# A change to a kernel

A Trainium2 kernel in Tile. Each change is traced through the code before it is run; then its result is given, and at the end why.

## The inputs

From the reference program:

~~~python
kernel_name = 'mk_perceiver_d2_seqx_r4_ae4c87'
~~~

The reference program's inputs, by name, type and shape:

~~~text
x: float32 [32, 64, 256]
ctx_1024: float32 [32, 256, 256]
mask_1x1xSxS2_ik1: int32 [1, 1, 64, 256]
L0_xattn_ln1_g: float32 [256]
L0_xattn_ln1_b: float32 [256]
L0_xattn_ln2_g: float32 [256]
L0_xattn_ln2_b: float32 [256]
L0_xattn_Wq: float32 [256, 1024]
L0_xattn_Wkv: float32 [256, 2048]
L0_xattn_Wo: float32 [1024, 256]
L0_attn_Wq: float32 [256, 256]
L0_attn_bq: float32 [256]
L0_attn_Wk: float32 [256, 256]
L0_attn_bk: float32 [256]
L0_attn_Wv: float32 [256, 256]
L0_attn_bv: float32 [256]
L0_attn_gamma: float32 [256]
L0_attn_beta: float32 [256]
L0_ffn_w_gate: int32 [768, 256]
L0_ffn_w_up: int32 [768, 256]
L0_ffn_w_down: int32 [256, 768]
L1_xattn_Wq: float32 [256, 256]
L1_xattn_bq: float32 [256]
L1_xattn_Wk: float32 [256, 256]
L1_xattn_bk: float32 [256]
L1_xattn_Wv: float32 [256, 256]
L1_xattn_bv: float32 [256]
L1_xattn_Wo: float32 [256, 256]
L1_xattn_bo: float32 [256]
L1_attn_ln_w: float32 [256]
L1_attn_ln_b: float32 [256]
L1_attn_Wi: float32 [64, 256]
L1_attn_bi: float32 [64]
L1_attn_Wf: float32 [64, 256]
L1_attn_bf: float32 [64]
L1_attn_Wz: float32 [64, 256]
L1_attn_bz: float32 [64]
L1_attn_Wo: float32 [64, 256]
L1_attn_bo: float32 [64]
L1_attn_Wp: float32 [256, 64]
L1_attn_bp: float32 [256]
L1_ffn_Wr: float32 [256, 8]
L1_ffn_br: float32 [8]
L1_ffn_W1: float32 [8, 256, 1024]
L1_ffn_b1: float32 [8, 1024]
L1_ffn_W2: float32 [8, 1024, 256]
L1_ffn_b2: float32 [8, 256]
~~~

## The kernel

This version passes the check below. Parts that the changes do not touch are left out, as marked.

~~~python
from contextlib import ExitStack
import concourse.bass as bass
import concourse.tile as tile
from concourse import mybir
from concourse.masks import make_identity
from concourse._compat import with_exitstack
F32 = mybir.dt.float32
I32 = mybir.dt.int32
AF = mybir.ActivationFunctionType
ALU = mybir.AluOpType
AX = mybir.AxisListType
P = 128
B, S, D = 32, 64, 256
S2 = 256
NT = B * S
NTILE = NT // P
KD = D // P
EPS = 1e-5
PP = {}
for _n, _w in (
    ("ln1_g", 2), ("ln1_b", 2), ("ln2_g", 2), ("ln2_b", 2), ("a_bq", 2), ("x_bq", 2), ("x_bk", 2),
    ("s_lnw", 2), ("s_lnb", 2), ("s_bi", 1), ("s_bf", 1), ("s_bz", 1), ("s_bo", 1), ("b1", 64),
):
    PP[_n] = (sum(w for _, w in PP.values()), _w)
NPP = sum(w for _, w in PP.values())
ROWS = {}
# ... lines 27 to 30 left out
NROWS = sum(w for _, w in ROWS.values())
@with_exitstack
def kernel_body(ctx: ExitStack, tc: tile.TileContext, d: dict, out: bass.AP):
    nc = tc.nc
    const = ctx.enter_context(tc.tile_pool(name="const", bufs=1))
    small = ctx.enter_context(tc.tile_pool(name="small", bufs=2))
# ... lines 37 to 39 left out
    def ps(tag, shape, name):
        return psum_now[0].tile(shape, F32, tag=tag, bufs=n_bufs[tag], name=name)
    def ps_mm(shape, name):
        return ps("mm", shape, name)
    def ps_s(shape, name):
        return ps("s", shape, name)
    def ps_pt(shape, name):
        return ps("pt", shape, name)
    def ps_o(shape, name):
        return ps("o", shape, name)
    turn = [0]
    def evac(o, i):
        turn[0] += 1
        if turn[0] % 2:
            nc.scalar.copy(o, i)
        else:
            nc.vector.tensor_copy(o, i)
    x = []
    for t in range(NTILE):
        xt = const.tile([P, D], F32, tag=f"x{t}", name=f"x{t}")
        nc.sync.dma_start(out=xt, in_=d["x"][t * P : (t + 1) * P, :])
        x.append(xt)
    pp = const.tile([P, NPP], F32, tag="pp", name="pp")
    nc.scalar.dma_start(out=pp, in_=d["pp"])
    rows = const.tile([P, NROWS], F32, tag="rows", name="rows")
    nc.gpsimd.dma_start(out=rows, in_=d["rows"].to_broadcast([P, NROWS]))
    def ppv(name, j=0):
        at = PP[name][0] + j
        return pp[:, at : at + 1]
    def row(name):
        at, w = ROWS[name]
        return rows[:, at : at + w]
    ident = const.tile([P, P], F32, tag="ident", name="ident")
    make_identity(nc, ident)
    headind = const.tile([P, 8], F32, tag="headind", name="headind")
    bd = const.tile([P, P], F32, tag="bd", name="bd")
    for t_, pat in ((headind, [[-16, 8]]), (bd, [[-16, 8], [0, 16]])):
# ... lines 77 to 84 left out
    hm = const.tile([P, 2], F32, tag="hm", name="hm")
    nc.vector.tensor_reduce(hm, headind.rearrange("p (j i) -> p i j", i=2), AX.X, ALU.add)
    nc.vector.tensor_scalar(hm, hm, -0.25, None, ALU.mult)
    mhalf = const.tile([P, 16], F32, tag="mhalf", name="mhalf")
    nc.gpsimd.memset(mhalf, -0.5)
    def ln_stats(srcs, name):
        n = len(srcs)
        st = small.tile([P, n, 6], F32, tag=f"st{n}", name=f"st_{name}")
        mv = small.tile([P, n, 2], F32, tag=f"mv{n}", name=f"mv_{name}")
# ... lines 94 to 96 left out
        ve = small.tile([P, n], F32, tag=f"ve{n}", name=f"ve_{name}")
        nc.vector.tensor_scalar(ve, mv[:, :, 1], EPS, None, ALU.add)
        r = small.tile([P, n], F32, tag=f"r{n}", name=f"r_{name}")
        nc.gpsimd.tensor_tensor(r, ve, mhalf[:, 0:n], ALU.pow)
        t_ = small.tile([P, n], F32, tag=f"t{n}", name=f"t_{name}")
# ... lines 102 to 105 left out
        return mv, r
    def ln_apply(o, src, mv, r, i):
        nc.vector.tensor_scalar(o, src, mv[:, i, 0:1], r[:, i : i + 1], ALU.subtract, ALU.mult)
    def transposed(dst, srcs, name, g=None, b=None):
        n = len(srcs)
        for kd in range(KD):
            pst = ps_pt([P, n * P], f"tr_{name}_{kd}")
            for i, s_ in enumerate(srcs):
                nc.tensor.transpose(pst[:, i * P : (i + 1) * P], s_[:, kd * P : (kd + 1) * P], ident)
            if g is None:
                evac(dst[:, kd, :], pst)
            else:
                nc.vector.tensor_scalar(dst[:, kd, :], pst, ppv(g, kd), ppv(b, kd), ALU.mult, ALU.add)
    def load(name, shape, src, pool, eng=None, dt=F32):
        t_ = pool.tile(shape, dt, tag=name, name=name)
        (eng or nc.sync).dma_start(out=t_, in_=src)
        return t_
    G = 4
    SK = S2 + S
    a_wq = load("a_wq", [P, KD, D], d["a_wq"].rearrange("(k p) n -> p k n", p=P), const, nc.gpsimd)
    a_wkv = load("a_wkv", [P, KD, 2 * D], d["a_wkv"].rearrange("(k p) n -> p k n", p=P), const, nc.gpsimd)
    with ExitStack() as s1:
        w = s1.enter_context(tc.tile_pool(name="s1w", bufs=1))
        p2 = s1.enter_context(tc.tile_pool(name="s1p2", bufs=2))
        p3 = s1.enter_context(tc.tile_pool(name="s1p3", bufs=3))
        psum_now[0] = s1.enter_context(tc.tile_pool(name="s1ps", bufs=1, space=bass.MemoryType.PSUM))
        n_bufs.update(mm=2, s=2, pt=2, u=2)
        wq = w.tile([P, KD, 1024], F32, tag="wq", name="wq")
        nc.scalar.dma_start(out=wq, in_=d["l0x_wq"].rearrange("(k p) n -> p k n", p=P))
        wk = w.tile([P, KD, 1024], F32, tag="wk", name="wk")
        nc.scalar.dma_start(out=wk, in_=d["l0x_wkv"][:, 0:1024].rearrange("(k p) n -> p k n", p=P))
        wv = w.tile([P, KD, 1024], F32, tag="wv", name="wv")
        nc.scalar.dma_start(out=wv, in_=d["l0x_wkv"][:, 1024:2048].rearrange("(k p) n -> p k n", p=P))
        wo = w.tile([P, 8, D], F32, tag="wo", name="wo")
        nc.gpsimd.dma_start(out=wo, in_=d["l0x_wo"].rearrange("(k p) n -> p k n", p=P))
        gb = w.tile([P, 4, KD, P], F32, tag="gb", name="gb")
        for n, name in enumerate(("ln1_g", "ln1_b", "ln2_g", "ln2_b")):
            pst = ps_pt([P, KD, P], f"gbp{n}")
            for kd in range(KD):
                col = p2.tile([P, P], F32, tag="gbcol", name=f"gbcol{n}_{kd}")
                nc.vector.tensor_copy(col, ppv(name, kd).to_broadcast([P, P]))
                nc.tensor.transpose(pst[:, kd, :], col, ident)
            evac(gb[:, n], pst)
        def affine(ap, n, width):
            for k, op in ((n, ALU.mult), (n + 1, ALU.add)):
                r_ = gb[:, k].rearrange("p k f -> p (k f)").unsqueeze(1).to_broadcast([P, width, D])
                nc.gpsimd.tensor_tensor(ap, ap, r_, op)
        wkT = w.tile([P, 8, D], F32, tag="wkT", name="wkT")
# ... lines 154 to 160 left out
        for g in range(B // G):
            mv, r = ln_stats(x[2 * g : 2 * g + 2], f"x0_{g}")
            la = p2.tile([P, 2, D], F32, tag="la", name=f"la{g}")
# ... lines 164 to 169 left out
            ls = p2.tile([P, 2, D], F32, tag="ls", name=f"ls{g}")
            nc.sync.dma_start(out=ls[0:64], in_=la[64:128])
            nc.sync.dma_start(out=ls[64:128], in_=la[0:64])
            lt = p2.tile([P, KD, G * S], F32, tag="latT", name=f"latT{g}")
            transposed(lt, [la[:, i, :] for i in range(2)], f"lat{g}")
            q = w.tile([P, 8, G * S], F32, tag="q", name=f"q{g}")
# ... lines 176 to 187 left out
            qk = w.tile([P, KD, G, 8, 2, S], F32, tag="qk", name=f"qk{g}")
# ... lines 189 to 198 left out
            for bp in range(2):
                t = 2 * g + bp
                cx = p2.tile([P, 4, D], F32, tag="cx", name=f"cx{t}")
# ... lines 202 to 211 left out
                uT = w.tile([P, KD, 8, 2, 2, S], F32, tag="uT", name=f"uT{t}")
                for b2 in range(2):
                    nm = f"{t}_{b2}"
                    cT = p2.tile([P, KD, SK + S], F32, tag="cT", name=f"cT{nm}")
# ... lines 216 to 220 left out
                    prs = [p3.tile([P, 2 * SK], F32, tag="pr", name=f"pr{nm}_{jp}", bufs=5) for jp in range(4)]
                    pT = [[], []]
                    for jj in range(2):
                        k0 = 0 if jj else S
                        pTp = [ps_pt([P, 4, P], f"pTp{nm}_{jj}_{n}") for n in range(2)]
                        for jp in range(4):
# ... lines 227 to 236 left out
                            nmax = p3.tile([P, 1], F32, tag="nmax", name=f"nmax{nm}_{j}", bufs=4)
                            nc.vector.tensor_reduce(nmax, sc, AX.X, ALU.max, negate=True)
                            sm = p3.tile([P, 1], F32, tag="sm", name=f"sm{nm}_{j}", bufs=4)
# ... lines 240 to 246 left out
                        for n in range(2):
                            pT_ = p2.tile([P, 4, P], F32, tag=f"pT{jj}{n}", name=f"pT{nm}_{jj}_{n}")
# ... lines 249 to 253 left out
                    pl = p2.tile([P, 4, P], F32, tag="pl", name=f"pl{nm}")
# ... lines 255 to 271 left out
                oT = p2.tile([P, 8, P], F32, tag="oT", name=f"oT{t}")
# ... lines 273 to 291 left out
    psum_now[0] = psum_scope.enter_context(tc.tile_pool(name="psum", bufs=1, space=bass.MemoryType.PSUM))
    n_bufs.clear()
    n_bufs.update(mm=3, s=2, pt=2, o=1)
    lw = ctx.enter_context(tc.tile_pool(name="lw", bufs=1))
    mw = ctx.enter_context(tc.tile_pool(name="mw", bufs=2))
    f_w = {}
    for name, c, n_ in (("f_wg", KD, 768), ("f_wu", KD, 768), ("f_wd", 6, D)):
        f_w[name] = lw.tile([P, c, n_], F32, tag=name, name=name)
# ... lines 300 to 302 left out
    x_wo = lw.tile([P, 2, D], F32, tag="x_wo", name="x_wo")
# ... lines 304 to 312 left out
    m_b2 = load("m_b2", [8, D], d["m_b2"], lw)
    def load_expert(e):
        w1 = mw.tile([P, KD, 1024], F32, tag="w1", name=f"w1_{e}")
        nc.sync.dma_start(out=w1, in_=d["m_w1"][e].rearrange("(k p) n -> p k n", p=P))
        w2 = mw.tile([P, 8, D], F32, tag="w2", name=f"w2_{e}")
        nc.sync.dma_start(out=w2, in_=d["m_w2"][e].rearrange("(k p) n -> p k n", p=P))
        return w1, w2
    def normed(pool, g, name):
        src = x[4 * g : 4 * g + 4]
        mv, r = ln_stats(src, f"{name}{g}")
        xn = []
        for i in range(4):
            n_ = pool.tile([P, D], F32, tag=f"xn{i}", name=f"xn_{name}{g}_{i}")
            ln_apply(n_, src[i], mv, r, i)
            xn.append(n_)
        return xn
    with ExitStack() as s2:
        p1 = s2.enter_context(tc.tile_pool(name="s2p1", bufs=1))
        p2 = s2.enter_context(tc.tile_pool(name="s2p2", bufs=2))
        p3 = s2.enter_context(tc.tile_pool(name="s2p3", bufs=3))
# ... lines 333 to 338 left out
        for g in range(4):
            xn = normed(p2, g, "la")
            xT = p2.tile([P, KD, 512], F32, tag="xT", name=f"xT_la{g}")
            transposed(xT, xn, f"la{g}")
            qT = p2.tile([P, KD, 512], F32, tag="qT", name=f"qT{g}")
# ... lines 344 to 351 left out
            for t in range(4):
# ... lines 353 to 357 left out
                k_ = p3.tile([P, D], F32, tag="lak", name=f"lak{nm}")
                nc.vector.tensor_tensor(k_, pkv[:, 0:D], row("a_bk"), ALU.add)
                nc.scalar.activation(k_, k_, AF.Relu)
                v_ = p3.tile([P, 2, P + 1], F32, tag="lav", name=f"lav{nm}")
# ... lines 362 to 369 left out
                for i in range(2):
# ... lines 371 to 376 left out
                    kvb = p3.tile([P, 2, P + 8], F32, tag="kvb", name=f"kvb{nm}_{i}")
# ... lines 378 to 386 left out
                    for c in range(2):
                        nc.tensor.matmul(
# ... lines 389 to 391 left out
                            start=True,
                            stop=True,
                        )
                den = p3.tile([P, 2, 8], F32, tag="laden", name=f"laden{nm}")
                nc.vector.tensor_scalar(den, pc[:, :, P : P + 8], 1e-6, None, ALU.max)
                nc.vector.reciprocal(den, den)
                y = p2.tile([P, D], F32, tag=f"y{t}", name=f"y{nm}")
                for c in range(2):
                    nc.vector.tensor_tensor(
                        y[:, c * P : (c + 1) * P].rearrange("p (h e) -> p h e", h=8),
                        pc[:, c, 0:P].rearrange("p (h e) -> p h e", h=8),
                        den[:, c, :].unsqueeze(2).to_broadcast([P, 8, 16]),
                        ALU.mult,
                    )
                nc.gpsimd.tensor_tensor(y, y, xn[t], ALU.add)
                ys.append(y)
            mv, r = ln_stats(ys, f"lay{g}")
            for t in range(4):
                y = ys[t]
                ln_apply(y, y, mv, r, t)
                nc.gpsimd.tensor_tensor(y, y, row("gamma"), ALU.mult)
                nc.gpsimd.tensor_tensor(y, y, row("beta"), ALU.add)
                nc.vector.tensor_tensor(x[4 * g + t], x[4 * g + t], y, ALU.add)
        for g in range(4):
            xn = normed(p2, g, "ff")
            xT = p2.tile([P, KD, 512], F32, tag="xT", name=f"xT_ff{g}")
            transposed(xT, xn, f"ff{g}")
            hT = p2.tile([P, 6, 512], F32, tag="ffh", name=f"ffh{g}")
            for f in range(6):
                pg = ps_mm([P, 512], f"ffg{g}_{f}")
                pu = ps_s([P, 512], f"ffu{g}_{f}")
                for dst, wt in ((pg, f_w["f_wg"]), (pu, f_w["f_wu"])):
                    for kd in range(KD):
                        nc.tensor.matmul(
                            dst, wt[:, kd, f * P : (f + 1) * P], xT[:, kd, :], start=(kd == 0), stop=(kd == KD - 1)
                        )
                sg = p3.tile([P, 512], F32, tag="sg", name=f"sg{g}_{f}")
                nc.scalar.activation(sg, pg, AF.Silu)
                nc.vector.tensor_tensor(hT[:, f, :], pu, sg, ALU.mult)
            for t in range(4):
                pd = ps_mm([P, D], f"ffd{g}_{t}")
                for f in range(6):
                    nc.tensor.matmul(
                        pd, hT[:, f, t * P : (t + 1) * P], f_w["f_wd"][:, f, :], start=(f == 0), stop=(f == 5)
                    )
                nc.vector.tensor_tensor(x[4 * g + t], pd, x[4 * g + t], ALU.add)
    psum_scope.close()
    with ExitStack() as s4:
        p1 = s4.enter_context(tc.tile_pool(name="s4p1", bufs=1))
        p2 = s4.enter_context(tc.tile_pool(name="s4p2", bufs=2))
        p3 = s4.enter_context(tc.tile_pool(name="s4p3", bufs=3))
        psum_now[0] = s4.enter_context(tc.tile_pool(name="s4ps", bufs=1, space=bass.MemoryType.PSUM))
        n_bufs.update(mm=1, s=4, pt=2, o=1)
        mi = p1.tile([P, S2], I32, tag="mi", name="mi")
        for i in range(2):
            nc.sync.dma_start(out=mi[64 * i : 64 * i + 64, :], in_=d["mask"])
        mb = p1.tile([P, S2], F32, tag="mb", name="mb")
        nc.vector.tensor_scalar(mb, mi, 0.0, 1e20, ALU.is_equal, ALU.mult)
        hsel = p1.tile([P, 2, 16], F32, tag="hsel", name="hsel")
# ... lines 451 to 453 left out
        vb = p1.tile([P, 2], F32, tag="vb", name="vb")
        vd = p1.tile([P, 2, P], F32, tag="vd", name="vd")
        nc.vector.tensor_tensor(
            vd,
            row("x_bv").rearrange("p (c f) -> p c f", c=2),
            ident.unsqueeze(1).to_broadcast([P, 2, P]),
            ALU.mult,
        )
        nc.vector.tensor_reduce(vb, vd, AX.X, ALU.add)
        for g in range(4):
            xn = normed(p2, g, "xa")
            xT = p2.tile([P, KD, 512], F32, tag="xT", name=f"xT_xa{g}")
            transposed(xT, xn, f"xa{g}")
            q = p2.tile([P, 2, 8, 2, S], F32, tag="q", name=f"xq{g}")
            for c in range(2):
                pq = ps_mm([P, 512], f"xaq{g}_{c}")
                for kd in range(KD):
                    nc.tensor.matmul(
                        pq, x_wq[:, kd, c * P : (c + 1) * P], xT[:, kd, :], start=(kd == 0), stop=(kd == KD - 1)
                    )
                for i in range(2):
                    nc.vector.tensor_scalar(
                        q[:, c, :, i, :],
                        pq.rearrange("p (b s) -> p b s", b=8),
                        ppv("x_bq", c),
                        hm[:, i : i + 1],
                        ALU.add,
                        ALU.mult,
                    )
            for bp in range(4):
                t = 4 * g + bp
                cT = p2.tile([P, KD, 512], F32, tag="xcT", name=f"xcT{t}")
                nc.sync.dma_start(out=cT, in_=d["ctxT"][t])
                kT = p2.tile([P, 2, 512], F32, tag="xkT", name=f"xkT{t}")
                for c in range(2):
                    pk = ps_mm([P, 512], f"xak{t}_{c}")
                    for kd in range(KD):
                        nc.tensor.matmul(
                            pk, x_wk[:, kd, c * P : (c + 1) * P], cT[:, kd, :], start=(kd == 0), stop=(kd == KD - 1)
                        )
                    nc.scalar.activation(kT[:, c, :], pk, AF.Identity, bias=ppv("x_bk", c))
                v = p2.tile([P, 2, 2, D], F32, tag="xv", name=f"xv{t}")
                for b2 in range(2):
                    pv = ps_mm([P, 2, D], f"xav{t}_{b2}")
                    for kc in range(2):
                        c0 = b2 * S2 + kc * P
# ... lines 500 to 508 left out
                oT = p2.tile([P, 2, 2, S], F32, tag="xoT", name=f"xoT{t}")
                for c in range(2):
                    nm = f"{t}_{c}"
                    scs = [ps_s([P, 2, S2], f"xsc{nm}_{j}") for j in range(4)]
                    for b2 in range(2):
                        for j in range(4):
                            r_ = slice(32 * j, 32 * j + 32)
                            nc.tensor.matmul(
                                scs[j][:, b2, :],
                                q[r_, c, 2 * bp + b2].rearrange("p i s -> p (i s)"),
                                kT[r_, c, b2 * S2 : (b2 + 1) * S2],
                                start=True,
                                stop=True,
                                tile_position=(32 * j, 0),
                            )
                    sm = p3.tile([P, 2, 4], F32, tag="xsm", name=f"xsm{nm}")
                    pr = p2.tile([P, 2, 4, S2], F32, tag="xpr", name=f"xpr{nm}")
                    for j in range(4):
                        for b2 in range(2):
                            ne = p3.tile([P, S2], F32, tag="xne", name=f"xne{nm}_{j}_{b2}")
                            nmax = p3.tile([P, 1], F32, tag="xnm", name=f"xnm{nm}_{j}_{b2}")
                            nc.vector.tensor_tensor_reduce(
                                ne, scs[j][:, b2, :], mb, 1.0, 3.0e38, ALU.add, ALU.min, nmax
                            )
                            nc.scalar.activation(
                                pr[:, b2, j, :], ne, AF.Exp, bias=nmax, scale=-1.0, accum_out=sm[:, b2, j : j + 1]
                            )
                    nc.vector.reciprocal(sm, sm)
                    ra = p3.tile([P, 2, 4, 32], F32, tag="xra", name=f"xra{nm}")
                    for b2 in range(2):
                        nc.vector.tensor_tensor(
                            ra[:, b2],
                            sm[:, b2].unsqueeze(2).to_broadcast([P, 4, 32]),
                            hsel.rearrange("p i e -> p (i e)").unsqueeze(1).to_broadcast([P, 4, 32]),
                            ALU.mult,
                        )
                    pR = ps_mm([P, 2, P], f"xrT{nm}")
                    for b2 in range(2):
                        nc.tensor.matmul(
                            pR[:, b2, :], ra[:, b2].rearrange("p j e -> p (j e)"), ident, start=True, stop=True
                        )
                    rT = p3.tile([P, 2, P], F32, tag="xrT", name=f"xrTs{nm}")
                    nc.scalar.copy(rT, pR)
                    po = ps_o([P, 2, P], f"xpo{nm}")
                    for b2 in range(2):
                        pTs = []
                        for kc in range(2):
                            pT_ps = ps_pt([P, 4, P], f"xpTp{nm}_{b2}_{kc}")
                            for j in range(4):
                                nc.tensor.transpose(
                                    pT_ps[:, j, :], pr[:, b2, j, kc * P : (kc + 1) * P], ident
                                )
                            pT = p3.tile([P, 4, P], F32, tag="xpT", name=f"xpT{nm}_{b2}_{kc}", bufs=4)
                            evac(pT, pT_ps)
                            pTs.append(pT)
                        for kc in range(2):
                            for j in range(4):
# ... lines 566 to 572 left out
                    om = p3.tile([P, 2, 2, S], F32, tag="xom", name=f"xom{nm}")
# ... lines 574 to 578 left out
                    )
                nc.gpsimd.tensor_tensor(x[t], x[t], row("x_bo"), ALU.add)
                pw = ps_mm([P, D], f"xpw{t}")
                for c in range(2):
                    nc.tensor.matmul(
# ... lines 584 to 586 left out
    psum_late = ctx.enter_context(tc.tile_pool(name="psum2", bufs=1, space=bass.MemoryType.PSUM))
    psum_now[0] = psum_late
    n_bufs.update(mm=3, s=2, pt=2, o=1)
    NB = B // 2
    with ExitStack() as s5:
        p1 = s5.enter_context(tc.tile_pool(name="s5p1", bufs=1))
        p2 = s5.enter_context(tc.tile_pool(name="s5p2", bufs=2))
        xTs = []
        for g in range(4):
            xn = normed(p2, g, "sl")
            mv, r = ln_stats(xn, f"sl2_{g}")
            for i in range(4):
                ln_apply(xn[i], xn[i], mv, r, i)
            xT = p1.tile([P, KD, 512], F32, tag=f"slT{g}", name=f"slT{g}")
            transposed(xT, xn, f"sl{g}", "s_lnw", "s_lnb")
            xTs.append(xT)
        def gate_tile(name):
            return p1.tile([P, NB, S + 1], F32, tag=name, name=name)
        li, lf, m, fs, iz, c_ = (gate_tile(n) for n in ("g_li", "g_lf", "g_m", "g_fs", "g_iz", "g_c"))
        z = p1.tile([P, NB, S], F32, tag="g_z", name="g_z")
        o = p1.tile([P, NB, S], F32, tag="g_o", name="g_o")
        tmp = p1.tile([P, NB, S], F32, tag="g_tmp", name="g_tmp")
        for t_, val in ((li, 0.0), (lf, -1e30), (fs, 0.0), (iz, 0.0)):
            nc.vector.memset(t_[:, :, 0:1], val)
        for n, bias in enumerate(("s_bi", "s_bf", "s_bz", "s_bo")):
            for gg in range(2):
                pg = ps_mm([P, 512], f"slg{n}_{gg}")
                for hh in range(2):
                    for kd in range(KD):
                        nc.tensor.matmul(
                            pg[64 * hh : 64 * hh + 64, :],
                            s_w[:, kd, 64 * n : 64 * n + 64],
                            xTs[2 * hh + gg][:, kd, :],
                            start=(kd == 0),
                            stop=(kd == KD - 1),
                        )
                pgv = pg.rearrange("p (b s) -> p b s", b=8)
                bs = slice(8 * gg, 8 * gg + 8)
                if n < 2:
                    dst = (li, lf)[n][:, bs, 1:]
                    nc.vector.tensor_scalar(dst, pgv, ppv(bias), -20.0, ALU.add, ALU.max)
                    nc.vector.tensor_scalar(dst, dst, 20.0, None, ALU.min)
                else:
                    nc.scalar.activation((z, o)[n - 2][:, bs, :], pgv, (AF.Tanh, AF.Sigmoid)[n - 2], bias=ppv(bias))
        def flat(t_):
            return t_.rearrange("p b s -> p (b s)")
        nc.vector.tensor_tensor_scan(flat(m), flat(lf), flat(li), 0.0, ALU.add, ALU.max)
        nc.vector.tensor_tensor(tmp, m[:, :, 0:S], lf[:, :, 1:], ALU.add)
        nc.vector.tensor_tensor(tmp, tmp, m[:, :, 1:], ALU.subtract)
        nc.scalar.activation(fs[:, :, 1:], tmp, AF.Exp)
        tmp2 = p1.tile([P, NB, S], F32, tag="g_tmp2", name="g_tmp2")
        nc.gpsimd.tensor_tensor(tmp2, li[:, :, 1:], m[:, :, 1:], ALU.subtract)
        nc.scalar.activation(tmp2, tmp2, AF.Exp)
        nc.vector.tensor_tensor(iz[:, :, 1:], tmp2, z, ALU.mult)
        nc.vector.tensor_tensor_scan(flat(c_), flat(fs), flat(iz), 0.0, ALU.mult, ALU.add)
        hT = p1.tile([P, NB, S], F32, tag="g_h", name="g_h")
        nc.scalar.activation(hT, c_[:, :, 1:], AF.Tanh)
        nc.vector.tensor_tensor(hT, hT, o, ALU.mult)
        for t in range(NTILE):
            hh, bb = divmod(2 * t, NB)
            r_ = slice(64 * hh, 64 * hh + 64)
            nc.gpsimd.tensor_tensor(x[t], x[t], row("s_bp"), ALU.add)
            pw = ps_mm([P, D], f"slp{t}")
            nc.tensor.matmul(
                pw, hT[r_, bb : bb + 2, :].rearrange("p b s -> p (b s)"), s_wp[r_, :], start=True, stop=True
            )
            nc.vector.tensor_tensor(x[t], pw, x[t], ALU.add)
    E = 8
    with ExitStack() as s6:
        p1 = s6.enter_context(tc.tile_pool(name="s6p1", bufs=1))
        p2 = s6.enter_context(tc.tile_pool(name="s6p2", bufs=2))
        xTs = []
        lg = ps_o([P, NTILE, E], "lg")
        for g in range(4):
            xn = normed(p2, g, "me")
            xT = p1.tile([P, KD, 512], F32, tag=f"meT{g}", name=f"meT{g}")
            transposed(xT, xn, f"me{g}")
            xTs.append(xT)
            for t in range(4):
                for kd in range(KD):
                    nc.tensor.matmul(
                        lg[:, 4 * g + t, :],
                        xT[:, kd, t * P : (t + 1) * P],
                        m_wr[:, kd, :],
                        start=(kd == 0),
                        stop=(kd == KD - 1),
                    )
        def te(name):
            return p1.tile([P, NTILE, E], F32, tag=name, name=name)
        def t1(name):
            return p1.tile([P, NTILE, 1], F32, tag=name, name=name)
        def spread(t_):
            return t_.to_broadcast([P, NTILE, E])
        xs, df, pw_ = te("xs"), te("df"), te("pw")
        lo, dm, tau, flo, fm = t1("lo"), t1("dm"), t1("tau"), t1("flo"), t1("fm")
        nc.vector.tensor_tensor(xs, lg, row("br").unsqueeze(1).to_broadcast([P, NTILE, E]), ALU.add)
        nc.vector.tensor_scalar(xs, xs, 0.5, None, ALU.mult)
        nc.vector.tensor_reduce(fm, xs, AX.X, ALU.max)
        nc.vector.tensor_scalar(lo, fm, -1.0, None, ALU.add)
        nc.vector.tensor_scalar(dm, fm, -((1.0 / E) ** 0.5), None, ALU.add)
        nc.vector.tensor_tensor(dm, dm, lo, ALU.subtract)
        def mass(at, dst):
            nc.vector.tensor_tensor(df, xs, spread(at), ALU.subtract)
            nc.vector.scalar_tensor_tensor(pw_, df, 0.0, df, ALU.max, ALU.mult)
            nc.vector.tensor_reduce(dst, pw_, AX.X, ALU.add)
        mass(lo, flo)
        nc.vector.tensor_scalar(flo, flo, -1.0, None, ALU.add)
        for _ in range(25):
            nc.vector.tensor_scalar(dm, dm, 0.5, None, ALU.mult)
            nc.vector.tensor_tensor(tau, lo, dm, ALU.add)
            mass(tau, fm)
            nc.vector.scalar_tensor_tensor(fm, fm, -1.0, flo, ALU.add, ALU.mult)
            nc.vector.scalar_tensor_tensor(fm, fm, 0.0, dm, ALU.is_ge, ALU.mult)
            nc.vector.tensor_tensor(lo, lo, fm, ALU.add)
        mass(tau, fm)
        nc.vector.reciprocal(fm, fm)
        nc.vector.tensor_tensor(pw_, pw_, spread(fm), ALU.mult)
        gate = te("gate")
        nc.vector.scalar_tensor_tensor(gate, pw_, 1e-9, pw_, ALU.is_gt, ALU.mult)
        for e in range(E):
            w1, w2 = load_expert(e)
            for g in range(4):
                hT = p2.tile([P, 8, 512], F32, tag="meh", name=f"meh{e}_{g}")
                for f in range(8):
                    ph = ps_mm([P, 512], f"meph{e}_{g}_{f}")
                    for kd in range(KD):
                        nc.tensor.matmul(
                            ph, w1[:, kd, f * P : (f + 1) * P], xTs[g][:, kd, :], start=(kd == 0), stop=(kd == KD - 1)
                        )
                    nc.scalar.activation(hT[:, f, :], ph, AF.Relu, bias=ppv("b1", e * 8 + f))
                for t in range(4):
                    t16 = 4 * g + t
                    if e == 0:
                        pgt = ps_pt([E, P], f"pgt{t16}")
                        nc.tensor.matmul(pgt, gate[:, t16, :], ident, start=True, stop=True)
                        gT = p2.tile([E, P], F32, tag="gT", name=f"gT{t16}")
                        nc.vector.tensor_copy(gT, pgt)
                        pb = ps_pt([P, D], f"pb{t16}")
                        nc.tensor.matmul(pb, gT, m_b2, start=True, stop=True)
                        nc.vector.tensor_tensor(x[t16], pb, x[t16], ALU.add)
                    py = ps_s([P, D], f"mepy{e}_{t16}")
                    for f in range(8):
                        nc.tensor.matmul(
                            py, hT[:, f, t * P : (t + 1) * P], w2[:, f, :], start=(f == 0), stop=(f == 7)
                        )
                    nc.vector.scalar_tensor_tensor(
                        x[t16], py, gate[:, t16, e : e + 1], x[t16], ALU.mult, ALU.add
                    )
                    if e == E - 1:
                        nc.sync.dma_start(out=out[t16 * P : (t16 + 1) * P, :], in_=x[t16])
def _laid_out(i):
    import numpy as np
    def cols(v):
        return v.reshape(-1, P).T
    def twice(v):
        return np.concatenate([v, v]).reshape(P, 1)
    ctx = i["ctx_1024"].reshape(B, S2, D)
    pp = {
        "ln1_g": cols(i["L0_xattn_ln1_g"]), "ln1_b": cols(i["L0_xattn_ln1_b"]),
        "ln2_g": cols(i["L0_xattn_ln2_g"]), "ln2_b": cols(i["L0_xattn_ln2_b"]),
        "a_bq": cols(i["L0_attn_bq"]), "x_bq": cols(i["L1_xattn_bq"]), "x_bk": cols(i["L1_xattn_bk"]),
        "s_lnw": cols(i["L1_attn_ln_w"]), "s_lnb": cols(i["L1_attn_ln_b"]),
        "s_bi": twice(i["L1_attn_bi"]), "s_bf": twice(i["L1_attn_bf"]),
        "s_bz": twice(i["L1_attn_bz"]), "s_bo": twice(i["L1_attn_bo"]), "b1": cols(i["L1_ffn_b1"]),
    }
    rows = {
        "a_bk": i["L0_attn_bk"], "a_bv": i["L0_attn_bv"], "gamma": i["L0_attn_gamma"], "beta": i["L0_attn_beta"],
        "x_bv": i["L1_xattn_bv"], "x_bo": i["L1_xattn_bo"], "s_bp": i["L1_attn_bp"], "br": i["L1_ffn_br"],
    }
    return {
        "x": i["x"].reshape(NT, D),
        "ctx": ctx.reshape(B * S2, D),
        "ctxT": ctx.reshape(B // 2, 2 * S2, KD, P).transpose(0, 3, 2, 1),
        "mask": i["mask_1x1xSxS2_ik1"].reshape(S, S2),
        "pp": np.concatenate([pp[n] for n in PP], axis=1),
        "rows": np.concatenate([rows[n] for n in ROWS]).reshape(1, NROWS),
        "l0x_wq": i["L0_xattn_Wq"], "l0x_wkv": i["L0_xattn_Wkv"], "l0x_wo": i["L0_xattn_Wo"],
        "a_wq": i["L0_attn_Wq"].T,
        "a_wkv": np.concatenate([i["L0_attn_Wk"].T, i["L0_attn_Wv"].T], axis=1),
        "f_wg": i["L0_ffn_w_gate"].T, "f_wu": i["L0_ffn_w_up"].T, "f_wd": i["L0_ffn_w_down"].T,
        "x_wq": i["L1_xattn_Wq"].T, "x_wk": i["L1_xattn_Wk"].T, "x_wv": i["L1_xattn_Wv"].T,
        "x_wo": i["L1_xattn_Wo"].T.reshape(8, 2, 16, D).transpose(1, 0, 2, 3).reshape(D, D),
        "s_w": np.concatenate([i[f"L1_attn_W{n}"] for n in "ifzo"], axis=0).T,
        "s_wp": np.concatenate([i["L1_attn_Wp"].T] * 2, axis=0),
        "m_wr": i["L1_ffn_Wr"], "m_w1": i["L1_ffn_W1"], "m_w2": i["L1_ffn_W2"], "m_b2": i["L1_ffn_b2"],
    }
def kernel(**inputs):
    import numpy as np
    import concourse.bacc as bacc
    from concourse.bass_utils import run_bass_kernel_spmd
    nc = bacc.Bacc("TRN2", target_bir_lowering=False, num_devices=1)
    arrays, args = {}, {}
    for name, a in _laid_out({k: np.asarray(v) for k, v in inputs.items()}).items():
        a = np.ascontiguousarray(a)
        arrays[f"in_{name}"] = a
        args[name] = nc.dram_tensor(f"in_{name}", a.shape, mybir.dt.from_np(a.dtype), kind="ExternalInput").ap()
    out = nc.dram_tensor("out", (NT, D), F32, kind="ExternalOutput").ap()
    with tile.TileContext(nc) as tc:
        kernel_body(tc, args, out)
    r = run_bass_kernel_spmd(nc, [arrays], core_ids=[0])
    return r.results[0]["out"].reshape(B, S, D)
~~~

## The check

Each version is built for the chip and then run in the instruction-level simulator with its race detector on. The run must end, and the outputs must be finite and agree with the reference within bounds. A version can fail by a data race, a semaphore race, a deadlock, NaN or inf, wrong values, a read of memory that it has not written, or a refusal by the build. The simulator fills memory that was never written with NaN and refuses most reads of bytes that still belong to an earlier tile. Tile gives a tile its slot at its first write; tiles of one tag take their slots in the order in which the code first writes them, while other ready work may be reordered; a deadlock over slots is found when the kernel is built.

## Change 1, to the kernel above

~~~diff
--- before.py
+++ after.py
@@ -652,16 +652,40 @@
             )
             nc.vector.tensor_tensor(x[t], pw, x[t], ALU.add)
     E = 8
+    CB = 3
     with ExitStack() as s6:
         p1 = s6.enter_context(tc.tile_pool(name="s6p1", bufs=1))
         p2 = s6.enter_context(tc.tile_pool(name="s6p2", bufs=2))
-        xTs = []
+        p3 = s6.enter_context(tc.tile_pool(name="s6p3", bufs=3))
+        dram = s6.enter_context(tc.tile_pool(name="s6d", bufs=1, space=bass.MemoryType.DRAM))
+        xd = dram.tile([NT, D], F32, tag="xd", name="xd")
+        ws = {e: load_expert(e) for e in range(2)}
+        def iota(name, shape, pattern, base, mult):
+            t_ = p1.tile(shape, F32, tag=name, name=name)
+            nc.gpsimd.iota(t_, pattern=pattern, base=base, channel_multiplier=mult, allow_small_or_imprecise_dtypes=True)
+            return t_
+        desc = iota("desc", [P, P], [[-1, P]], P, 0)
+        irow = iota("irow", [P, P], [[1, P]], 0, 0)
+        slot = iota("slot", [P, 2 * CB * P], [[1, 2 * CB * P]], 0, 0)
+        sp = iota("sp", [P, NTILE], [[P, NTILE]], 0, 1)
+        c8 = iota("c8", [P, E], [[-16, E]], 0, 1)
+        ttop = p1.tile([P, 1], F32, tag="ttop", name="ttop")
+        nc.vector.tensor_tensor(c8, c8, headind, ALU.mult)
+        nc.vector.tensor_reduce(ttop, c8, AX.X, ALU.add)
+        nc.vector.tensor_scalar(ttop, ttop, 1.0, 128.0, ALU.add, ALU.mult)
+        hoff = p1.tile([P, 1], F32, tag="hoff", name="hoff")
+        nc.vector.tensor_scalar(hoff, hm[:, 1:2], -4.0 * CB * P, None, ALU.mult)
+        before = p1.tile([P, P], F32, tag="before", name="before")
+        nc.gpsimd.affine_select(
+            out=before, in_=bd, compare_op=ALU.is_gt, fill=0.0, base=0, pattern=[[1, P]], channel_multiplier=-1
+        )
         lg = ps_o([P, NTILE, E], "lg")
         for g in range(4):
             xn = normed(p2, g, "me")
-            xT = p1.tile([P, KD, 512], F32, tag=f"meT{g}", name=f"meT{g}")
+            for i in range(4):
+                nc.sync.dma_start(out=xd[(4 * g + i) * P : (4 * g + i + 1) * P, :], in_=xn[i])
+            xT = p2.tile([P, KD, 512], F32, tag="meT", name=f"meT{g}")
             transposed(xT, xn, f"me{g}")
-            xTs.append(xT)
             for t in range(4):
                 for kd in range(KD):
                     nc.tensor.matmul(
@@ -701,39 +725,204 @@
         mass(tau, fm)
         nc.vector.reciprocal(fm, fm)
         nc.vector.tensor_tensor(pw_, pw_, spread(fm), ALU.mult)
-        gate = te("gate")
-        nc.vector.scalar_tensor_tensor(gate, pw_, 1e-9, pw_, ALU.is_gt, ALU.mult)
+        gate = p1.tile([P, E, NTILE], F32, tag="gate", name="gate")
+        nc.vector.scalar_tensor_tensor(gate.rearrange("p e t -> p t e"), pw_, 1e-9, pw_, ALU.is_gt, ALU.mult)
+        gT_ps = ps_pt([P, P], "gT_ps")
+        nc.tensor.transpose(gT_ps, gate.rearrange("p e t -> p (e t)"), ident)
+        key = p1.tile([P, P], F32, tag="key", name="key")
+        nc.vector.scalar_tensor_tensor(key, gT_ps, 0.0, desc, ALU.is_gt, ALU.mult)
+        gT = p1.tile([P, P], F32, tag="gT", name="gT")
+        nc.scalar.copy(gT, gT_ps)
+        cnt = p1.tile([P, 1], F32, tag="cnt", name="cnt")
+        work = p1.tile([P, P], F32, tag="work", name="work")
+        nc.vector.tensor_scalar(work, key, 0.0, None, ALU.is_gt)
+        nc.vector.tensor_reduce(cnt, work, AX.X, ALU.add)
+        pcb = ps_s([P, 1], "pcb")
+        nc.tensor.matmul(pcb, before, cnt, start=True, stop=True)
+        pce = ps_s([P, E], "pce")
+        nc.tensor.matmul(pce, cnt.to_broadcast([P, P]), headind, start=True, stop=True)
+        ids = p1.tile([P, P + 2], F32, tag="ids", name="ids")
+        base = ids[:, P : P + 1]
+        nc.vector.tensor_scalar(ids[:, P + 1 : P + 2], ttop, -128.0, None, ALU.add)
+        nc.vector.tensor_tensor(base, pcb, hoff, ALU.add)
+        top = p1.tile([P, 1], F32, tag="top", name="top")
+        nc.vector.tensor_tensor(top, base, cnt, ALU.add)
+        ctot = p1.tile([P, E], F32, tag="ctot", name="ctot")
+        nc.vector.tensor_copy(ctot, pce)
+        a, b_ = key, work
+        for k in range(16):
+            nc.vector.max(out=ids[:, 8 * k : 8 * k + 8], in_=a)
+            if k < 15:
+                nc.vector.match_replace(out=b_, in_to_replace=ids[:, 8 * k : 8 * k + 8], in_values=a, imm_value=0.0)
+                a, b_ = b_, (p1.tile([P, P], F32, tag="work2", name="work2") if k == 0 else a)
+        nc.vector.tensor_scalar(ids[:, 0:P], ids[:, 0:P], -1.0, ttop, ALU.mult, ALU.add)
+        oh = p1.tile([P, 2 * CB * P], F32, tag="oh", name="oh")
+        hend = p1.tile([P, 1], F32, tag="hend", name="hend")
+        nc.vector.tensor_scalar(hend, hoff, float(CB * P), None, ALU.add)
+        nc.vector.tensor_tensor(top, top, hend, ALU.min)
+        nc.vector.tensor_scalar(oh, slot, base, None, ALU.is_ge)
+        nc.vector.scalar_tensor_tensor(oh, slot, top, oh, ALU.is_lt, ALU.mult)
+        for t in range(NTILE):
+            pgt = ps_pt([E, P], f"pgt{t}")
+            nc.tensor.matmul(pgt, gate[:, :, t], ident, start=True, stop=True)
+            g8 = p2.tile([E, P], F32, tag="g8", name=f"g8_{t}")
+            nc.scalar.copy(g8, pgt)
+            pb = ps_s([P, D], f"pb{t}")
+            nc.tensor.matmul(pb, g8, m_b2, start=True, stop=True)
+            nc.vector.tensor_tensor(x[t], pb, x[t], ALU.add)
+            nc.sync.dma_start(out=out[t * P : (t + 1) * P, :], in_=x[t])
+        def lookup(name, nb, sel, ids_, gT_, rows_, s_of, count):
+            rl = ps_o([P, nb, P + 2], f"rl{name}")
+            rg = ps_pt([P, nb, P], f"rg{name}")
+            for k in range(nb):
+                nc.tensor.matmul(rl[:, k, :], sel(k), ids_[rows_], start=True, stop=True)
+            for k in range(nb):
+                nc.tensor.matmul(rg[:, k, :], sel(k), gT_[rows_], start=True, stop=True)
+            pos = p2.tile([P, nb], F32, tag=f"pos{nb}", name=f"pos{name}")
+            nc.vector.tensor_tensor(pos, s_of[0], rl[:, :, P], ALU.subtract)
+            idf = p2.tile([P, nb], F32, tag=f"idf{nb}", name=f"idf{name}")
+            gs = p2.tile([P, nb], F32, tag=f"gs{nb}", name=f"gs{name}")
+            junk = p2.tile([P, P], F32, tag="junk", name=f"junk{name}")
+            for k in range(nb):
+                nc.vector.scalar_tensor_tensor(
+                    junk, irow, pos[:, k : k + 1], rl[:, k, 0:P], ALU.is_equal, ALU.mult, accum_out=idf[:, k : k + 1]
+                )
+            idg = p2.tile([P, nb], I32, tag=f"idg{nb}", name=f"idg{name}")
+            nc.vector.tensor_copy(idg, idf)
+            tt = p2.tile([P, nb], F32, tag=f"tt{nb}", name=f"tt{name}")
+            nc.vector.tensor_tensor(tt, idf, rl[:, :, P + 1], ALU.subtract)
+            for k in range(nb):
+                nc.vector.scalar_tensor_tensor(
+                    junk, irow, tt[:, k : k + 1], rg[:, k, :], ALU.is_equal, ALU.mult, accum_out=gs[:, k : k + 1]
+                )
+            ida = p2.tile([P, nb], I32, tag=f"ida{nb}", name=f"ida{name}")
+            em = p2.tile([P, nb], F32, tag=f"em{nb}", name=f"em{name}")
+            nc.vector.tensor_scalar(em, s_of[1], count, 4096.0, ALU.is_ge, ALU.mult)
+            nc.vector.tensor_tensor(ida, em, idf, ALU.add)
+            return idg, ida, gs
+        def expert(name, nb, w1, w2, b1, idg, ida, gs):
+            N = nb * P
+            xg = p2.tile([P, nb, D], F32, tag=f"xg{nb}", name=f"xg{name}")
+            for k in range(nb):
+                nc.gpsimd.indirect_dma_start(
+                    out=xg[:, k, :], out_offset=None, in_=xd[:, :],
+                    in_offset=bass.IndirectOffsetOnAxis(ap=idg[:, k : k + 1], axis=0),
+                )
+            xT = p2.tile([P, KD, N], F32, tag=f"xgT{nb}", name=f"xgT{name}")
+            transposed(xT, [xg[:, k, :] for k in range(nb)], f"xg{name}")
+            hT = p2.tile([P, 8, N], F32, tag=f"meh{nb}", name=f"meh{name}")
+            for f in range(8):
+                ph = ps_mm([P, N], f"meph{name}_{f}")
+                for kd in range(KD):
+                    nc.tensor.matmul(
+                        ph, w1[:, kd, f * P : (f + 1) * P], xT[:, kd, :], start=(kd == 0), stop=(kd == KD - 1)
+                    )
+                nc.scalar.activation(hT[:, f, :], ph, AF.Relu, bias=b1(f))
+            for k in range(nb):
+                py = ps_s([P, D], f"mepy{name}_{k}")
+                for f in range(8):
+                    nc.tensor.matmul(
+                        py, hT[:, f, k * P : (k + 1) * P], w2[:, f, :], start=(f == 0), stop=(f == 7)
+                    )
+                y = p3.tile([P, D], F32, tag="mey", name=f"mey{name}_{k}")
+                nc.vector.tensor_scalar(y, py, gs[:, k : k + 1], None, ALU.mult)
+                nc.gpsimd.indirect_dma_start(
+                    out=out, out_offset=bass.IndirectOffsetOnAxis(ap=ida[:, k : k + 1], axis=0),
+                    in_=y, in_offset=None, compute_op=ALU.add, bounds_check=NT - 1, oob_is_err=False,
+                )
         for e in range(E):
-            w1, w2 = load_expert(e)
-            for g in range(4):
-                hT = p2.tile([P, 8, 512], F32, tag="meh", name=f"meh{e}_{g}")
+            if e not in ws:
+                ws[e] = load_expert(e)
+            g, h = divmod(e, 2)
+            r_ = slice(32 * g, 32 * g + 32)
+            at = h * CB * P
+            idg, ida, gs = lookup(
+                f"{e}", CB, lambda k: oh[r_, at + k * P : at + (k + 1) * P], ids, gT, r_,
+                (sp[:, h * CB : (h + 1) * CB], sp[:, 0:CB]), ctot[:, e : e + 1],
+            )
+            expert(f"{e}", CB, ws[e][0], ws[e][1], lambda f: ppv("b1", e * 8 + f), idg, ida, gs)
+        thr = iota("thr", [P, E, NTILE - CB], [[0, E], [P, NTILE - CB]], CB * P, 0)
+        i8 = iota("i8", [P, E], [[1, E]], 0, 0)
+        ones8 = p1.tile([P, E], F32, tag="ones8", name="ones8")
+        nc.gpsimd.memset(ones8, 1.0)
+        ext = p1.tile([P, E], F32, tag="ext", name="ext")
+        cum = p1.tile([P, E], F32, tag="cum", name="cum")
+        nc.vector.tensor_tensor(thr, ctot.unsqueeze(2).to_broadcast([P, E, NTILE - CB]), thr, ALU.is_gt)
+        nc.vector.tensor_reduce(ext, thr, AX.X, ALU.add)
+        nc.vector.tensor_tensor_scan(cum, ones8, ext, 0.0, ALU.mult, ALU.add)
+        nbi = p1.tile([P, 1], I32, tag="nbi", name="nbi")
+        nc.vector.tensor_copy(nbi, cum[:, E - 1 : E])
+        nc.vector.tensor_tensor(ext, cum, ext, ALU.subtract)
+        nc.vector.tensor_tensor(base, base, hoff, ALU.subtract)
+        top2 = p1.tile([P, 1], F32, tag="top2", name="top2")
+        nc.vector.tensor_tensor(top2, base, cnt, ALU.add)
+        ctr = p1.tile([P, 1], F32, tag="ctr", name="ctr")
+        nc.vector.memset(ctr, 0.0)
+        n_more = nc.values_load(
+            nbi[0:1, 0:1], min_val=0, max_val=E * (NTILE - CB),
+            skip_runtime_bounds_check_because="a sum of E counts of at most NTILE - CB comparisons each",
+        )
+        with tc.For_i(0, n_more, 1):
+            def lt(name, shape, dt=F32):
+                return p1.tile(shape, dt, tag=name, name=name)
+            def picked(name, src):
+                tmp, r_ = lt(f"{name}_t", [P, E]), lt(name, [P, 1])
+                nc.vector.tensor_tensor(tmp, src, oneh, ALU.mult)
+                nc.vector.tensor_reduce(r_, tmp, AX.X, ALU.add)
+                return r_
+            past, ecur, oneh = lt("past", [P, E]), lt("ecur", [P, 1]), lt("oneh", [P, E])
+            nc.vector.tensor_scalar(past, cum, ctr, None, ALU.is_le)
+            nc.vector.tensor_reduce(ecur, past, AX.X, ALU.add)
+            nc.vector.tensor_scalar(oneh, i8, ecur, None, ALU.is_equal)
+            idwf, idw = lt("idwf", [P, 10]), lt("idw", [P, 10], I32)
+            erow = lt("erow", [P, 2])
+            nc.vector.tensor_scalar(erow[:, 0:1], ecur, float(D), None, ALU.mult)
+            nc.vector.tensor_scalar(erow[:, 1:2], ecur, 1024.0, None, ALU.mult)
+            nc.vector.tensor_scalar(idwf[:, 0:2], sp[:, 0:2], erow[:, 0:1], None, ALU.add)
+            nc.vector.tensor_scalar(idwf[:, 2:10], sp[:, 0:8], erow[:, 1:2], None, ALU.add)
+            nc.vector.tensor_copy(idw, idwf)
+            w1 = mw.tile([P, KD, 1024], F32, tag="w1", name="w1_m")
+            w2 = mw.tile([P, 8, D], F32, tag="w2", name="w2_m")
+            bs = lt("bs", [P, 1])
+            prev = picked("prev", ext)
+            nc.vector.tensor_tensor(bs, ctr, prev, ALU.subtract)
+            nc.vector.tensor_scalar(bs, bs, float(CB), float(P), ALU.add, ALU.mult)
+            mine = picked("mine", headind)
+            lo_, hi_ = lt("lo_", [P, 1]), lt("hi_", [P, 1])
+            nc.vector.tensor_scalar(mine, mine, -1.0e6, 1.0e6, ALU.mult, ALU.add)
+            nc.vector.tensor_tensor(lo_, base, bs, ALU.subtract)
+            nc.vector.tensor_tensor(lo_, lo_, mine, ALU.add)
+            nc.vector.tensor_tensor(hi_, top2, bs, ALU.subtract)
+            ohm = lt("ohm", [P, P])
+            nc.vector.tensor_scalar(ohm, irow, lo_, None, ALU.is_ge)
+            nc.vector.scalar_tensor_tensor(ohm, irow, hi_, ohm, ALU.is_lt, ALU.mult)
+            sm_ = lt("sm_", [P, 1])
+            nc.vector.tensor_tensor(sm_, sp[:, 0:1], bs, ALU.add)
+            count = picked("count", ctot)
+            idg, ida, gs = lookup("m", 1, lambda k: ohm, ids, gT, slice(0, P), (sm_, sm_), count)
+            b1t, b1m = lt("b1t", [P, 8, E]), lt("b1m", [P, 8])
+            at = PP["b1"][0]
+            nc.vector.tensor_tensor(
+                b1t,
+                pp[:, at : at + 64].rearrange("p (e f) -> p f e", e=E),
+                oneh.unsqueeze(1).to_broadcast([P, 8, E]),
+                ALU.mult,
+            )
+            nc.vector.tensor_reduce(b1m, b1t, AX.X, ALU.add)
+            def fetch():
+                for kd in range(KD):
+                    nc.gpsimd.indirect_dma_start(
+                        out=w1[:, kd, :], out_offset=None, in_=d["m_w1"].rearrange("e d f -> (e d) f"),
+                        in_offset=bass.IndirectOffsetOnAxis(ap=idw[:, kd : kd + 1], axis=0),
+                    )
                 for f in range(8):
-                    ph = ps_mm([P, 512], f"meph{e}_{g}_{f}")
-                    for kd in range(KD):
-                        nc.tensor.matmul(
-                            ph, w1[:, kd, f * P : (f + 1) * P], xTs[g][:, kd, :], start=(kd == 0), stop=(kd == KD - 1)
-                        )
-                    nc.scalar.activation(hT[:, f, :], ph, AF.Relu, bias=ppv("b1", e * 8 + f))
-                for t in range(4):
-                    t16 = 4 * g + t
-                    if e == 0:
-                        pgt = ps_pt([E, P], f"pgt{t16}")
-                        nc.tensor.matmul(pgt, gate[:, t16, :], ident, start=True, stop=True)
-                        gT = p2.tile([E, P], F32, tag="gT", name=f"gT{t16}")
-                        nc.vector.tensor_copy(gT, pgt)
-                        pb = ps_pt([P, D], f"pb{t16}")
-                        nc.tensor.matmul(pb, gT, m_b2, start=True, stop=True)
-                        nc.vector.tensor_tensor(x[t16], pb, x[t16], ALU.add)
-                    py = ps_s([P, D], f"mepy{e}_{t16}")
-                    for f in range(8):
-                        nc.tensor.matmul(
-                            py, hT[:, f, t * P : (t + 1) * P], w2[:, f, :], start=(f == 0), stop=(f == 7)
-                        )
-                    nc.vector.scalar_tensor_tensor(
-                        x[t16], py, gate[:, t16, e : e + 1], x[t16], ALU.mult, ALU.add
-                    )
-                    if e == E - 1:
-                        nc.sync.dma_start(out=out[t16 * P : (t16 + 1) * P, :], in_=x[t16])
+                    nc.gpsimd.indirect_dma_start(
+                        out=w2[:, f, :], out_offset=None, in_=d["m_w2"].rearrange("e f d -> (e f) d"),
+                        in_offset=bass.IndirectOffsetOnAxis(ap=idw[:, 2 + f : 3 + f], axis=0),
+                    )
+            fetch()
+            expert("m", 1, w1, w2, lambda f: b1m[:, f : f + 1], idg, ida, gs)
+            nc.vector.tensor_scalar(ctr, ctr, 1.0, None, ALU.add)
 def _laid_out(i):
     import numpy as np
     def cols(v):
~~~

### Trace

1. Hunks in order.
 - First: `CB = 3`, a `p3` pool, a DRAM tile `xd`, preloaded `ws`, constants `desc/irow/slot/sp/c8/ttop/hoff/before`. `xn[i]` goes to `xd`; `meT` moves to `p2`.
 - Second: `gate` becomes [P, E, NTILE]; its transpose feeds per-tile sorted id lists. `x[t]` plus the bias part goes to `out` early.
 - `lookup` uses tags o and pt; `expert` uses pt, mm and s. Eight static experts take 384 rows each, and a `tc.For_i` takes the rest. Results enter `out` by scatter with `compute_op=ALU.add`.
 - The dense expert loop is removed.

2. Are the constants right? Row p of the transposed gate is e*16+t. `c8` is p-16j, times `headind`, summed: t. So `ttop` = (t+1)*128. `desc` is 128-col. For t=3, col=5: key 123, id = 512-123 = 389 = 3*128+5. `hm[:,1]` is -0.25 for odd experts, so `hoff` = -0.25 * -1536 = 384 for odd and 0 for even. These agree. They use `headind` and `bd` as block indicators of value 1, which the existing -0.25 scale and the block pattern support; the building lines are left out.

3. Does the sort lose entries? k=0: maxima from `key`, replaced into `work`; then a=`work`, b_=`work2`. k=1: reads `work`, writes `work2`; then a=`work2`, b_=`work`. k=14 still replaces; k=15 only takes maxima. That is 16*8 = 128 columns, all of `ids[:,0:P]`. The first overwrite of `work` comes after `tensor_reduce(cnt, work...)`, a WAR dependency that Tile tracks. Nonzero keys in a row are distinct. Exhausted rows give key 0, but `cnt` limits their use. Closed.

4. Prefix sums: `before[p,f]` keeps f-p > 0 inside a block, so `pcb` is the exclusive sum of counts within the expert. `pce` has all rows equal to the expert totals. `cnt` is written before either matmul. `pcb` and `pce` take the two s slots and both are read before `pb0` needs one. Closed.

5. Selection by hand. Expert 0: rows 0:32, columns 0:384. An odd expert in those rows has base at least 384, so contributes nothing there. Expert 5: g=2, h=1, rows 64:96, at=384. Even rows have top at most 384, so contribute nothing. Expert 7: rows 96:128, columns up to 767 of 768. When an even base exceeds 384, top is 384 and the range is empty. One row at most is selected.
 `pos` = slot - base, which indexes the tile's list; `idf` gets the id, `tt` gets id-128t, `gs` the gate. With no row selected, `rl` and `rg` are zero, so `idf`=0, `gs`=0, and `ida`=4096, above `NT - 1`, with `oob_is_err=False`. Closed.

6. Do the matmuls with 32 rows meet the array rules? `oh[r_,...]` and `ids_[rows_]` share start 0, 32, 64 or 96. No `tile_position` is given, while the existing xattn matmul gives `(32 * j, 0)`. The Trainium skill's TensorE page says the position must match operand start partitions at 0/32/64/96, so all four are legal in hardware. Existing `s_wp[r_, :]` at 64 leaves the position to the builder. Whether the builder derives 96 too is not visible; this remains a risk, not a finding.

7. PSUM space: `rl` is 3*130*4 = 1560 bytes, `rg` 1536, `ph` 1536, each within a 2048-byte bank. mm 3 + s 2 + pt 2 + o 1 = 8 banks. In `rl` each `start=True` clears bits in the bank, not data (the Trainium skill's PSUM page), and no group accumulates across another. `lg` shares the o slot and is last read by `xs`, before `rl0`. No tile held needs a later tile of its own tag: `rl` and `rg` are released by `lookup`'s own reads. Closed.

8. Vector operands: `pos`, `tt` and the two `scalar_tensor_tensor` calls each take one PSUM tensor, with pointer scalars in SBUF. `em` uses a pointer and an immediate. Gpsimd touches no PSUM: `affine_select` reads `bd`, iota writes SBUF. Scalar copies `gT_ps`. `accum_out` with is_equal then mult must sum; the one-hot makes the sum the selected value. The reduction is not stated on the line, but no other meaning follows from the code.

9. SBUF: the four `meT` slots (16 KiB) leave. `meh` goes from 32 to 24 KiB; `xg`, `xgT`, `meh1`, `meT`, masks and lists add some 45 KiB. With about 94 KiB of const, lw and mw this stays near 185 KiB against 208. Closed.

10. Weights: `ws` 0 and 1 fill the two mw slots. Expert 2's load waits for expert 0's matmuls, issued on sync after the `out` writes; nothing those matmuls need is behind it. No cycle. In the loop `w1_m` and `w2_m` are written by all ten gathers before their matmuls: 2 rows-blocks from `idw[:,0:2]` = 256e+128k+p, eight from `idw[:,2:10]` = 1024e+128f+p. Correct.

11. Is `xd` read before written? Sixteen sync writes cover 2048 rows; the gather reads `xd[:, :]`, a tile, so RAW is tracked over the whole tensor. Closed.

12. Are accesses to `out` ordered? First write: `nc.sync.dma_start(out=out[...], in_=x[t])`. Then gpsimd scatters add into `out`, two experts often naming the same token. The DMA page warns that an accumulating DMA next to another access of the same bytes needs a semaphore wait. Here no wait is written by hand. Tile generates all semaphores from recorded accesses; `out` is a DRAM tensor rather than a pool tile. If its accesses are recorded like others, dynamic offsets cover the whole tensor and every scatter waits. Within one DMA the in-bounds ids are distinct, since a token appears once per expert. The ordering rests on Tile's record; no printed line breaks it.

13. Loop: suppose `ctot[0]`=500, `ctot[1]`=300. `thr` compares with 384, 512, ... giving ext 1, 0. Trip 0: ctr=0, cum[0]=1 not <= 0, ecur=0, prev=0, bs=(0+3)*128=384. `mine` is 0 for expert 0 and 1e6 elsewhere, so only its rows select. `base` has had `hoff` removed first, after the static lookups read it (WAR tracked). `sm_`=384+p, `count`=500, so p from 116 is dropped. The last possible comparison starts at 384+12*128 = 1920, covering 2048. `ctr` is incremented at the end and starts at a memset 0. Gates, ids and biases (`b1m`, f index of 64 columns) are all written before use. Closed.

14. Weighing: index arithmetic, slots, banks and initialisation close. The riskiest new access is the scatter-add into `out`, ordered by Tile's dependencies on that tensor, with the default array position at partition 96 second. Neither yields a demonstrated failure, so the forecast is a pass with moderate doubt.

Verdict before the run: it passes the check (chance of passing: 60 in 100).

### Result

The version passed the check. It also gave the right result on a Trainium2 chip.

## Why change 1 passed

A near version was refused by the build:

~~~text
AssertionError: tensor_scalar on nc.gpsimd: op0=mod and op1=bypass must each be one of bypass, add, subtract, mult, max, min, is_equal, is_gt, is_ge, is_le, is_lt, the Pool engine's TENSOR_SCALAR op set (neuron-cc: NCC_IXCG966 "Instruction engine check failed (Pool)"; a bit-vector op pair is a Vector-engine-only form there, NCC_IBIR766). not_equal and the bit-vector ops run on nc.vector.tensor_scalar; divide, pow, mod and abs_max on neither engine's tensor_scalar
  line 905, in kernel: kernel_body(tc, args, out)
  line 851, in kernel_body: idg, ida, gs = lookup(
  line 805, in lookup: nc.gpsimd.tensor_scalar(tt, idf, 128.0, None, ALU.mod)
~~~

From that version to this one (the hunks that bear on the fault; 5 others are left out):

~~~diff
--- before.py
+++ after.py
@@ -743,6 +742,7 @@
         pce = ps_s([P, E], "pce")
         nc.tensor.matmul(pce, cnt.to_broadcast([P, P]), headind, start=True, stop=True)
-        ids = p1.tile([P, P + 1], F32, tag="ids", name="ids")
+        ids = p1.tile([P, P + 2], F32, tag="ids", name="ids")
         base = ids[:, P : P + 1]
+        nc.vector.tensor_scalar(ids[:, P + 1 : P + 2], ttop, -128.0, None, ALU.add)
         nc.vector.tensor_tensor(base, pcb, hoff, ALU.add)
         top = p1.tile([P, 1], F32, tag="top", name="top")
@@ -783,7 +771,7 @@
             nc.tensor.matmul(pb, g8, m_b2, start=True, stop=True)
             nc.vector.tensor_tensor(x[t], pb, x[t], ALU.add)
-            nc.sync.dma_start(out=acc[t * P : (t + 1) * P, :], in_=x[t])
-        def lookup(name, nb, sel, ids_, gT_, rows_, s_of, count, padtok):
-            rl = ps_o([P, nb, P + 1], f"rl{name}")
+            nc.sync.dma_start(out=out[t * P : (t + 1) * P, :], in_=x[t])
+        def lookup(name, nb, sel, ids_, gT_, rows_, s_of, count):
+            rl = ps_o([P, nb, P + 2], f"rl{name}")
             rg = ps_pt([P, nb, P], f"rg{name}")
             for k in range(nb):
@@ -803,5 +791,5 @@
             nc.vector.tensor_copy(idg, idf)
             tt = p2.tile([P, nb], F32, tag=f"tt{nb}", name=f"tt{name}")
-            nc.gpsimd.tensor_scalar(tt, idf, 128.0, None, ALU.mod)
+            nc.vector.tensor_tensor(tt, idf, rl[:, :, P + 1], ALU.subtract)
             for k in range(nb):
                 nc.vector.scalar_tensor_tensor(
~~~

The easiest place to break was recovering a token's column within its 128-token tile, which `lookup` needs to pick the gate. The near version wrote `nc.gpsimd.tensor_scalar(tt, idf, 128.0, None, ALU.mod)`. The build refused it: `op0=mod` is outside "the Pool engine's TENSOR_SCALAR op set". The message adds that mod is on neither engine's `tensor_scalar`, so renaming the engine alone would not do. This rule comes from the message.

The passing version carries the remainder's base as data. `ids` grows to `P + 2` columns, and `ttop` minus 128 fills column 129 with 128t. The one-hot matmul brings it along in `rl`, and `nc.vector.tensor_tensor(tt, idf, rl[:, :, P + 1], ALU.subtract)` leaves the column. For id 389, t is 3 and 389 - 384 = 5. Subtract is a Vector op here, with one input in SBUF and one in PSUM, which the skill's PSUM page allows. An empty slot gives 0 - 0 = 0 and a zero `rg`, so its gate is 0. The wider `rl` is 3 * 130 * 4 = 1560 bytes, inside a 2048-byte bank.

The refusal stopped the near version before any run, so its `padtok` argument and its writes to `acc` were never tried in a run.

The trace in hindsight. Steps 5, 7 and 8 decided it: `tt` gets id minus 128t, `rl` fits its bank at 1560 bytes, and `tt` is a Vector operation with one PSUM input. Step 9's total rests on left-out lines and an estimate; step 8's summing `accum_out` and step 12's ordering through Tile's record of `out` rest on assumptions. The pass, with the right chip result, settles these for this program, and also step 6's doubt about rows starting at partition 96, which experts 6 and 7 use. How many trips the `For_i` loop took is not shown, so step 13's trip is by hand only.

To carry over. When a remainder or other unusual ALU op is needed, check that instruction's op set on its engine; where an index is built from a known tile base, check that carrying the base and subtracting it gives the same value with an ordinary op.
